# A change to a kernel

A Trainium2 kernel in raw Bass. Each change is traced through the code before it is run; then its result is given, and at the end why.

## The inputs

From the reference program:

~~~python
kernel_name = 'mk_flamingo_gated_d1_seqx_r2_81eb84'
~~~

The reference program's inputs, by name, type and shape:

~~~text
x: float32 [8, 512, 512]
ctx_1024: float32 [8, 512, 512]
g_xattn: float32 [1]
g_ffn: float32 [1]
L0_xattn_Wq_c: float32 [512, 512]
L0_xattn_bq_c: float32 [512]
L0_xattn_Wk_s: float32 [512, 512]
L0_xattn_bk_s: float32 [512]
L0_xattn_Wv_s: float32 [512, 512]
L0_xattn_bv_s: float32 [512]
L0_xattn_Wq_s: float32 [512, 512]
L0_xattn_bq_s: float32 [512]
L0_xattn_Wk_c: float32 [512, 512]
L0_xattn_bk_c: float32 [512]
L0_xattn_Wv_c: float32 [512, 512]
L0_xattn_bv_c: float32 [512]
L0_xattn_Wg: float32 [512, 1024]
L0_xattn_bg: float32 [512]
L0_ffn_router_w: float32 [512, 8]
L0_ffn_router_b: float32 [8]
L0_ffn_expert_w: float32 [8, 512, 512]
L0_ffn_expert_b: float32 [8, 512]
~~~

## The kernel

This version passes the check below. Parts that the changes do not touch are left out, as marked.

~~~python
from contextlib import ExitStack
import concourse.bass as bass
from concourse import mybir
from concourse.alu_op_type import AluOpType as ALU
F32 = mybir.dt.float32
F32R = mybir.dt.float32r
BF16 = mybir.dt.bfloat16
I32 = mybir.dt.int32
ACT = mybir.ActivationFunctionType
AX = mybir.AxisListType.X
P = 128
B, L, H, E = 8, 512, 512, 8
C = H // P
T = L // P
N = B * L
SCALE = float(H) ** -0.5
EPS = 1e-5
HI, LO = 0, 1
PASSES = ((HI, HI), (HI, LO), (LO, HI))
TILES = (N + E * (P - 1)) // P
SLOTS = E * N + TILES * P
EARLY = 20
ROWS, NORMED, PAIR, BIAS, BANK, OUT = 6, 3, 3, 7, 4, 4
LOADS = 4
SP_LOADS = 4
FIRST_LATE = 14
FILLS = 5
LINE = 16
ROWX = H + LINE
PARTS = 3
WG_S, A_X, A_C, CT, XT, WV_S, WV_C, WG_C, PAIRS = range(9)
LATE = (WG_C, WV_S, WV_C, WG_S)
# ... lines 33 to 35 left out
    def __init__(self, sync, scalar, vector, gpsimd, tensor):
        self.sync, self.scalar, self.vector, self.gpsimd, self.tensor = sync, scalar, vector, gpsimd, tensor
def f32(ap):
    return ap.bitcast(F32)
def gated_attention_and_experts(nc, x, ctx_in, g_xattn, g_ffn, Wq_c, bq_c, Wk_s, bk_s, Wv_s, bv_s,
# ... lines 41 to 45 left out
    x1_dram = nc.dram_tensor("x1_rows", (N + 1, ROWX), F32, kind="Internal").ap()
    x1_early = nc.dram_tensor("x1_rows_early", (N - L, ROWX), F32, kind="Internal").ap()
    list_dram = nc.dram_tensor("token_lists", (SLOTS, LINE), I32, kind="Internal").ap()
    with ExitStack() as top:
        def sb(name, shape, dt=F32):
            return top.enter_context(nc.sbuf_tensor(name, shape, dt))
        k = Shared()
        with ExitStack() as scope:
            k.slot_as_f32 = [scope.enter_context(nc.sbuf_tensor(f"slot{i}_as_f32", [P, 2, C, H], F32)) for i in range(9)]
# ... lines 55 to 60 left out
        k.c_col = sb("c_col", [P, 2, C])
        k.bv_col = sb("bv_col", [P, 2, C])
        k.bg_half = sb("bg_half", [P, C])
        k.tanh_g = sb("tanh_g", [P, 2])
        k.router_parts = sb("router_parts", [P, C, PARTS, E], BF16)
# ... lines 66 to 77 left out
        with nc.sbuf_tensor("pairs_as_f32", [P, 2, 2 * C * L], F32) as pairs_as_f32:
            k.pairs_as_f32 = pairs_as_f32
        k.mm_bank, k.tr_bank, k.u_bank = (
            [top.enter_context(nc.psum_tensor(f"{name}{i}", [P, 512], F32)) for i in range(n)]
# ... lines 82 to 84 left out
                                        bq_s=bq_s, Wk_c=Wk_c, bk_c=bk_c, bv_c=bv_c, bg=bg, g_xattn=g_xattn,
                                        g_ffn=g_ffn, router_w=router_w, router_b=router_b))
        with ExitStack() as scope:
            attention = attention_part(nc, scope, top, k, x_rows, c_rows, x1_dram, x1_early, list_dram, expert_w,
                                       (Wg[:, 0:H], Wv_s, Wv_c, Wg[:, H:2 * H]), weights)
        experts = experts_part(nc, top, k, x1_dram, x1_early, list_dram, out_rows, expert_b, attention)
        with nc.Block(no_gpsimd_drain=True) as block:
            @block.sync
            def _(sp):
                attention.sync(sp, weights.sync(sp), experts.sync(sp))
            @block.scalar
            def _(act):
                attention.scalar(act, weights.scalar(act), experts.scalar(act))
            @block.vector
            def _(dve):
                attention.vector(dve, weights.vector(dve), experts.vector(dve))
            @block.gpsimd
            def _(pool):
                attention.gpsimd(pool, weights.gpsimd(pool), experts.gpsimd(pool))
            @block.tensor
            def _(pe):
                attention.tensor(pe, weights.tensor(pe), experts.tensor(pe))
def product(pe, bank, lhsT, rhs, start=True, stop=True, before=lambda c: None):
    n = 0
    for c in range(C):
        before(c)
        for a, b in PASSES:
            last = pe.matmul(bank, lhsT(a, c), rhs(b, c), start=start and n == 0,
                             stop=stop and n == C * len(PASSES) - 1)
            n += 1
    return last
def await_count(engine, carrier, semaphore, count):
    engine.wait_ge(semaphore, count)
    engine.sem_inc(carrier, 1)
SCALED = 3
WARM = 24
WEIGHTS_STEPS = ("WARM", "B", "W", "ACC", "SC", "AC", "A", "AE", "FOLD", "SM")
def opening_steps():
    names = """WARM0 W00 AC00 W01 XS0 AC01 W02 XS1 W03 B0 XN0 XN1 XS2 XS3 AC02 XT0 XT1 XN2 XN3 ACC00 AC03
               AE00 ACC01 AE01 XT2 XT3 AE02 ACC02 AE03 ACC03 W10 SC00 SC01"""
    return [step_of(name) for name in names.split()]
def step_of(name):
    kind = name.rstrip("0123456789")
    digits = [int(x) for x in name[len(kind):]]
    return kind, 0, digits[0] if len(digits) == 2 else 0, digits[-1]
def weights_part(nc, top, k, x1_dram, list_dram, w):
    arena, ident, desk = k.arena, k.ident, k.slot_as_f32[A_C]
    bank, b_bank, row_bank = k.u_bank, k.mm_bank[0], k.mm_bank[0]
    def sem(name):
        return top.enter_context(nc.semaphore(name))
    place = [0]
    def on_desk(n, rows=P):
        place[0] += n
        return desk[0:rows, HI].rearrange("p c h -> p (c h)")[:, place[0] - n:place[0]]
    folded = [[desk[:, LO, 2 * d + i] for i in range(2)] for d in range(2)]
    b_rows, b_cols, ones = on_desk(P, 7 * C), on_desk(4 * C), on_desk(P)
    b_product, b_const = on_desk(2 * C), on_desk(2)
    g_raw, zeros = on_desk(2), on_desk(ROWX // LINE, LINE)
    in_parts = on_desk(3 * C * E).rearrange("p (n c e) -> p n c e", n=3, c=C)
    router_sb, router_rest = in_parts[:, 0], in_parts[:, 1:3]
    rank_i, tile_i, list_i = (on_desk(n).bitcast(I32) for n in (E, TILES, E))
    scaled = [on_desk(H) for _ in range(SCALED)]
    fill_i = k.slot_as_f32[WG_S][:, HI].rearrange("p c h -> p (c h)")[:, 0:SLOTS // P // FILLS * LINE].bitcast(I32)
    raw = [[k.slot_as_f32[WG_C][:, 0], k.slot_as_f32[WG_C][:, 1]],
           [k.slot_as_f32[CT][:, HI], k.slot_as_f32[CT][:, LO]]]
    pair = [[arena[:, WG_S], arena[:, PAIRS]], [arena[:, WV_S], arena[:, WV_C]]]
    raw_loaded, raw_loaded_2 = [sem(f"raw_loaded{c}") for c in range(C)], sem("raw_loaded_of_2")
    b_loaded, small_loaded, filled, drams_filled = sem("b_loaded"), sem("small_loaded"), sem("filled"), sem("drams_filled")
    consts, scalars_ready = sem("consts"), sem("scalars_ready")
    pool_chain, dve_links = sem("w_pool_chain"), sem("w_dve_chain")
    b_tr, b_ready = sem("b_transposed"), sem("b_ready")
    nat_hi, nat_lo = sem("nat_hi"), sem("nat_lo")
    scaled_up, folded_up, folded_col = sem("scaled_up"), sem("folded_up"), sem("folded_col")
    router_split = sem("router_split")
    group_mm, group_hi, group_lo = sem("w_group_mm"), sem("w_group_hi"), sem("w_group_lo")
    fold_mm, fold_read = sem("fold_mm"), sem("fold_read")
    VECTORS = ("bk_s", "bq_c", "bk_c", "bq_s", "bv_s", "bv_c", "bg")
    SMALL = 16 * 5
    def column(d, n, c):
        return b_cols[:, C * (2 * d + n) + c:C * (2 * d + n) + c + 1]
    def sync(sp):
        def load_first(c):
            for i, name in enumerate(("Wq_c", "Wk_s")):
                sp.dma_start(raw[0][i][:, c], w[name][c * P:(c + 1) * P, :]).then_inc(raw_loaded[c], 16)
        def load_second():
            for i, name in enumerate(("Wq_s", "Wk_c")):
                sp.dma_start(raw[1][i], w[name].rearrange("(c p) h -> p c h", p=P)).then_inc(raw_loaded_2, 16)
        def load_small():
            for i, g in enumerate(("g_xattn", "g_ffn")):
                sp.dma_start(g_raw[:, i:i + 1], w[g].partition_broadcast(P),
                             allow_slow_non_contiguous=True).then_inc(small_loaded, 16)
            sp.dma_start(router_sb, w["router_w"].rearrange("(c p) e -> p c e", p=P),
                         allow_slow_non_contiguous=True).then_inc(small_loaded, 16)
            sp.dma_start(k.router_b[:], w["router_b"].partition_broadcast(P)).then_inc(small_loaded, 16)
            sp.wait_ge(filled, 1)
            sp.dma_start(x1_dram[N:N + 1, :].rearrange("o (p n) -> (o p) n", p=LINE), zeros).then_inc(small_loaded, 16)
        return load_first, load_second, load_small
    def scalar(act):
        for i, b in enumerate(VECTORS):
            act.dma_start(b_rows[C * i:C * i + C], w[b].rearrange("(c p) -> c p", p=P)).then_inc(b_loaded, 16)
        evicted, added = [0], [0]
        def run(step):
            kind, _, d, i = step
            if kind == "W":
                if d == 0:
                    act.wait_ge(raw_loaded[i], 32)
                elif i == 0:
                    act.wait_ge(raw_loaded_2, 32)
                for n in range(2):
                    act.activation(pair[d][n][:, HI, i], raw[d][n][:, i], ACT.Copy).then_inc(nat_hi, 1)
            elif kind == "SC":
                for n in range(d + 1):
                    if i == 0 and n == 0 and d == 0:
                        act.wait_ge(b_ready, 1)
                    to = folded[d][n]
                    if i > 0:
                        to = scaled[added[0] % SCALED]
                        if added[0] >= SCALED:
                            act.wait_ge(folded_up, added[0] - SCALED + 1)
                        added[0] += 1
                    act.activation(to, raw[d][n][:, i], ACT.Copy, scale=column(d, n, i)).then_inc(scaled_up, 1)
            elif kind == "SM":
                act.wait_ge(small_loaded, SMALL)
                act.activation(k.tanh_g[:], g_raw, ACT.Tanh).then_inc(scalars_ready, 1)
            elif kind == "FOLD" and i != 1:
                act.wait_ge(fold_read, i + 1)
            elif kind == "AE":
                evicted[0] += 1
                if d == 1 and i == 0:
                    act.wait_ge(router_split, 2 * PARTS - 1)
                act.wait_ge(group_mm, evicted[0])
                act.activation(arena[:, A_X + d, HI, i], bank[i][:], ACT.Copy).then_inc(group_hi, 1)
        def fill_lists(n):
            if n == 0:
                act.wait_ge(filled, 2)
            act.dma_start(list_dram.rearrange("(f p n) o -> f p (n o)", f=FILLS, p=P)[n], fill_i).then_inc(drams_filled, 16)
        def lists_filled():
            act.wait_ge(drams_filled, 16 * FILLS)
        return run, fill_lists, lists_filled
    def gpsimd(pool):
        done = [0]
        def then(ins):
            done[0] += 1
            ins.then_inc(pool_chain, 1)
            pool.wait_ge(pool_chain, done[0])
# ... lines 230 to 242 left out
        then(pool.iota(list_i, pattern=[[N, E]], base=0, channel_multiplier=0))
# ... lines 244 to 249 left out
        def run(step):
            kind, _, d, c = step
            if kind == "SC" and c > 0:
                for i in range(d + 1):
                    n = added[0]
                    if d == 0:
                        pool.wait_ge(scaled_up, c + 1)
                    else:
                        pool.wait_ge(scaled_up, C + 2 * c + i + 1)
                    if c > 1:
                        pool.wait_ge(folded_up, n - d)
                    pool.tensor_tensor(folded[d][i], folded[d][i], scaled[n % SCALED], ALU.add).then_inc(folded_up, 1)
                    added[0] += 1
            elif kind == "FOLD" and c == 2:
                pool.wait_ge(group_mm, C)
                pool.memset(fill_i, N).then_inc(filled, 1)
        def lists_filled():
            pool.wait_ge(drams_filled, 16 * FILLS)
        return run, lists_filled
    def vector(dve):
        links = [0]
        def then(ins):
            links[0] += 1
            ins.then_inc(dve_links, 1)
            dve.wait_ge(dve_links, links[0])
        def split_router():
            rest = router_sb
            for part in range(PARTS):
                dve.tensor_copy(k.router_parts[:, :, part], rest).then_inc(router_split, 1)
                dve.wait_ge(router_split, 2 * part + 1)
                if part < PARTS - 1:
                    dve.tensor_tensor(router_rest[:, part], rest, k.router_parts[:, :, part],
                                      ALU.subtract).then_inc(router_split, 1)
                    dve.wait_ge(router_split, 2 * part + 2)
                    rest = router_rest[:, part]
        def run(step):
            kind, _, d, i = step
            if kind == "B":
                dve.wait_ge(b_tr, 1)
                then(dve.tensor_copy(b_cols, b_bank[:, 0:4 * C]))
                dve.tensor_copy(k.bv_col[:].rearrange("p d c -> p (d c)"), b_bank[:, 4 * C:6 * C])
                dve.tensor_scalar(k.bg_half[:], b_bank[:, 6 * C:7 * C], 0.5, None, ALU.mult).then_inc(b_ready, 1)
                by_direction = b_cols.rearrange("p (d i c) -> p d i c", d=2, i=2)
                product_of = b_product.rearrange("p (d c) -> p d c", d=2)
                then(dve.tensor_tensor(product_of, by_direction[:, :, 0], by_direction[:, :, 1], ALU.mult))
                then(dve.reduce_sum(b_const, product_of, axis=AX))
            elif kind == "ACC":
                dve.wait_ge(raw_loaded[i], 32)
                if i == 0:
                    ins = dve.tensor_scalar(folded[0][1], raw[0][1][:, i], column(0, 1, i), None, ALU.mult)
                else:
                    dve.wait_ge(folded_col, i)
                    ins = dve.scalar_tensor_tensor(folded[0][1], raw[0][1][:, i], column(0, 1, i), folded[0][1],
                                                   ALU.mult, ALU.add)
                ins.then_inc(folded_col, 1)
            elif kind == "W":
                for n in range(2):
                    dve.wait_ge(nat_hi, 8 * d + 2 * i + n + 1)
                    dve.tensor_tensor(pair[d][n][:, LO, i], raw[d][n][:, i], f32(pair[d][n][:, HI, i]),
                                      ALU.subtract).then_inc(nat_lo, 1)
            elif kind == "SM":
                dve.wait_ge(scalars_ready, 1)
                split_router()
            elif kind == "FOLD":
                dve.wait_ge(fold_mm, i + 1)
                if i != 1:
                    ins = dve.tensor_copy(k.c_col[:, i // 2], bank[3][:, 0:C])
                if i != 0:
                    dve.tensor_scalar(k.u_const[:, i // 2:i // 2 + 1], bank[3][:, C:C + 1], SCALE, None, ALU.mult)
                    ins = dve.tensor_copy(k.u_row[:, i // 2], row_bank[:])
                ins.then_inc(fold_read, 1)
                dve.wait_ge(fold_read, i + 1)
            elif kind == "AE":
                dve.wait_ge(group_hi, C * d + i + 1)
                dve.tensor_tensor(arena[:, A_X + d, LO, i], bank[i][:], f32(arena[:, A_X + d, HI, i]),
                                  ALU.subtract).then_inc(group_lo, 1)
        return run
    def tensor(pe):
        def run(step):
            kind, _, d, i = step
            if kind == "B":
                pe.wait_ge(consts, 2)
                pe.wait_ge(b_loaded, 16 * len(VECTORS))
                pe.transpose(b_bank[:, 0:7 * C], b_rows, ident[0:7 * C, 0:7 * C]).then_inc(b_tr, 1)
            elif kind == "AC":
                pe.wait_ge(nat_lo, 2 * i + 2)
                for m in range(C):
                    for n, (a, b) in enumerate(PASSES):
                        last = pe.matmul(bank[m][:], pair[0][0][:, a, i, m * P:(m + 1) * P], pair[0][1][:, b, i],
                                         start=i == 0 and n == 0, stop=i == C - 1 and n == len(PASSES) - 1)
                    if i == C - 1:
                        last.then_inc(group_mm, 1)
            elif kind == "A":
                if i == 0:
                    pe.wait_ge(nat_lo, 16)
                    pe.wait_ge(group_lo, C)
                if i == 3:
                    pe.wait_ge(fold_read, 3)
                product(pe, bank[i][:], lambda a, c: pair[1][0][:, a, c, i * P:(i + 1) * P],
                        lambda b, c: pair[1][1][:, b, c]).then_inc(group_mm, 1)
            elif kind == "FOLD":
                if i == 0:
                    pe.wait_ge(folded_col, C)
                    pe.wait_ge(group_lo, C)
                else:
                    pe.wait_ge(folded_up, (C - 1, 3 * (C - 1))[i - 1])
                    pe.wait_ge(fold_read, i)
                at = i // 2
                if i != 1:
                    for m in range(C):
                        last = pe.matmul(bank[3][:, m:m + 1], folded[at][1][:, m * P:(m + 1) * P], ones[:, 0:1],
                                         start=True, stop=True)
                if i != 0:
                    pe.matmul(bank[3][:, C:C + 1], ones, b_const[:, at:at + 1], start=True, stop=True)
                    last = pe.matmul(row_bank[:], ones, folded[at][0], start=True, stop=True)
                last.then_inc(fold_mm, 1)
            elif kind == "WARM":
                pe.wait_ge(consts, 1)
                for n in range(WARM):
                    pe.transpose(b_bank[:, 0:P], ident[:], ident[:])
        return run
    part = Part(sync, scalar, vector, gpsimd, tensor)
# ... lines 372 to 375 left out
    def one(kind, rel, d, i):
        return [(kind, rel, d, i)]
# ... lines 378 to 422 left out
def steps_of_the_last_gate(cur, load):
    gather = lambda *ns: [("GA", 0, 0, n) for n in ns]
    s = gather(0, 1, 2) + load(16, 17) + cur("U", 1, 3) + [("EL", 0, 0, 6)] + load(18, 19)
    s += cur("GC", 0, 0) + load(20, 21) + cur("ND", 0, 0) + cur("ND", 0, 1)
    s += cur("GC", 0, 1) + load(22, 23) + cur("ND", 0, 2) + cur("ND", 0, 3)
    s += cur("GC", 0, 2) + load(24, 25) + cur("GC", 0, 3) + load(26, 27) + [("EL", 0, 0, 7)] + gather(3, 4)
    s += cur("GS", 0, 0) + [("TN", 0, 0, 0)] + load(28) + cur("GS", 0, 1) + load(29, 30)
    return s + cur("GS", 0, 2) + load(31) + [("TP", 0, 0, 0)] + cur("GS", 0, 3)
IN_PLACES = {("C", 0): (0, 1), ("C", 2): (0, 2), ("X", 2): (0, 3),
             ("C", 1): (1, 1), ("C", 3): (1, 2), ("X", 3): (1, 3),
             ("X", 0): (2, 1), ("X", 1): (2, 2)}
IN_PLACES_FIRST = {("C", 0): (0, 2), ("C", 3): (0, 3), ("C", 1): (1, 3), ("C", 2): (2, 2)}
IN_LOADS = (3, 3, 2)
def steps_after():
    names = """GA5 T0 M0 M1 MX0 MX1 T1 BS0 M2 M3 T2 NM0 BS1 MX2 T3 NT0 NM1 MX3 BS2 T4 NR0 BS3 T5 LG0 LR0 NT1 NM2 NR1
               T6 LG1 LR1 NT2 NM3 NR2 T7 LG2 LR2 NT3 NR3 T8 LG3 LR3 RT0 IW0 T9 RK0 T10 TB3 RS1
               T11 TB4 RS2 T12 TB5 RS3 TB6 LI0"""
    names = names.split() + [f"T{n}" for n in range(13, TILES)] + ["END0"]
    return [(name.rstrip("0123456789"), 0, 0, int(name.lstrip("ABCDEFGHIJKLMNOPQRSTUVWXYZ"))) for name in names]
EXPERTS_STEPS = ("TB", "GA", "IW", "TN", "TP", "T", "LI", "END")
EXPERT_ORDER = (A_X, WV_S, A_C, CT, XT, WV_C, PAIRS, WG_C)
def attention_part(nc, scope, top, k, x_rows, c_rows, x1_dram, x1_early, list_dram, expert_w,
                   late_weights, weights):
    arena, ident, ones_bf, before_bf = k.arena, k.ident, k.ones_bf, k.before_bf
    u_row, u_const, c_col, bv_col = k.u_row, k.u_const, k.c_col, k.bv_col
    bg_half, tanh_g, router_parts = k.bg_half, k.tanh_g, k.router_parts
    rank_of_e, list_end = k.rank_of_e, k.list_end
    minus_half, token_ids, in_tile = k.minus_half, k.token_ids, k.in_tile
    junk, bn_x, mv_x, row_next = k.junk, k.bn_x, k.mv_x, k.row_next
    def sb(name, shape, dt=F32):
        return scope.enter_context(nc.sbuf_tensor(name, shape, dt))
    def sem(name):
        return top.enter_context(nc.semaphore(name))
# ... lines 456 to 479 left out
    def part_of_rows(i, part):
        if part < 2:
            return normed_t[:, part]
        return (normed, diff)[i % 2][:, 0:H // 2].bitcast(BF16).rearrange("p (c t) -> p c t", c=C)
# ... lines 484 to 495 left out
        sem(n) for n in ("tanh_done", "kept_ready", "nd_ready", "nd_used", "mix_done"))
# ... lines 497 to 501 left out
        sem(n) for n in ("shifted", "l_exp_done", "one_hot_ready", "ranks_read", "slots_ready", "gate_ready"))
# ... lines 503 to 513 left out
    def per_dir(b, d, i):
        return 8 * b + 4 * d + i + 1
    def per_batch(b, i):
        return 4 * b + i + 1
    def per_slot(b, t):
        return 2 * b + t // 2 + 1
    def tile(i):
        return slice(i * P, (i + 1) * P)
    def place_of(kind, b, t):
        places = IN_PLACES_FIRST if isinstance(b, int) and b == 0 else IN_PLACES
        return places[kind, t][0]
    def loads_of(kind, b, t):
        places = IN_PLACES_FIRST if isinstance(b, int) and b == 0 else IN_PLACES
        buf, nth = places[kind, t]
        return 16 * (IN_LOADS[buf] * b + nth)
    def x_of(b, t):
        if isinstance(b, int) and b == 0:
            return k.pairs_as_f32[:, 1, t * H:(t + 1) * H]
        return in_tile[:, place_of("X", b, t), 0:H]
    def c_of(b, t):
        if isinstance(b, int) and b == 0 and t == T - 1:
            return k.slot_as_f32[WG_S][:, LO, 0]
        return in_tile[:, place_of("C", b, t), 0:H]
    def x_is_loaded(engine, b, t):
        if isinstance(b, int) and b == 0:
            engine.wait_ge(first_x_loaded[t // 2], 32)
        else:
            engine.wait_ge(in_loaded[place_of("X", b, t)], loads_of("X", b, t))
    def keys_of(d):
        return CT if d == 0 else XT
    def queries_of(d):
        return XT if d == 0 else CT
    def expert_chunk(n):
        return EXPERT_ORDER[n // C], n % C
    slot_of_gs = k.slot_as_f32[WG_S][:].rearrange("p a c h -> p (a c h)")
    def x1_of(b, i):
        if isinstance(b, int) and b == B - 1 and i > 0:
            return slot_of_gs[:, (OUT + i - 1) * H:(OUT + i) * H]
        return x1_tile[:, i % 2]
# ... lines 553 to 556 left out
        elif place in (WV_S, WV_C, XT):
# ... lines 558 to 566 left out
    def tr_bank_of(step):
        kind, rel, d, i = step
        if kind in ("M", "WT") or kind in ("NT", "CT", "XT") and rel == 0:
            return tr_bank[i % 2]
        return tr_bank[0 if kind in ("PT", "RK") else 1]
    IN_MM = ("Q", "V", "S", "G")
    IN_TR = ("PT", "CT", "XT", "M", "NT", "RK", "WT")
    class Banks:
        def __init__(self):
            self.n = 0
        def take(self, step):
# ... lines 578 to 586 left out
            if kind not in IN_MM:
                return None
            self.n += 1
            return mm_bank[(self.n - 1) % 2]
    def wait_readers(pe, b, step):
        kind, rel, d, i = step
# ... lines 593 to 600 left out
        elif kind in ("G", "GS"):
# ... lines 602 to 615 left out
        def rows(b, t):
            return bass.ds(b * L + t * P, P)
        def after_x(b, t):
            await_count(sp, waits_passed_sp, xt_tr, per_batch(b, t))
            await_count(sp, waits_passed_sp, x_dotted, per_batch(b, t))
        def after_c(b, t):
            await_count(sp, waits_passed_sp, ct_tr, per_batch(b, t))
            await_count(sp, waits_passed_sp, c_dotted, per_batch(b, t))
        def load_x(b, t):
            buf = place_of("X", b, t)
            sp.dma_start(in_tile[:, buf, 0:H], x_rows[rows(b, t), :]).then_inc(in_loaded[buf], 16)
        def load_c(b, t):
            buf = place_of("C", b, t)
            sp.dma_start(c_of(b, t), c_rows[rows(b, t), :]).then_inc(in_loaded[buf], 16)
        def load_residual(b, t):
            await_count(sp, waits_passed_sp, x1_stored[t % 2], 16 * (per_slot(b, t) - 1))
            await_count(sp, waits_passed_sp, x1_copied[t % 2], 16 * (per_slot(b, t) - 1))
            await_count(sp, waits_passed_sp, normed_ready, per_batch(b, t) - 2)
            sp.dma_start(x1_tile[:, t % 2], x_rows[rows(b, t), :]).then_inc(res_loaded[t % 2], 16)
        def load_first_residual(b):
            sp.dma_start(x1_tile[:, 0], x_rows[rows(b, 0), :]).then_inc(res_loaded[0], 16)
        def load_residual_after_the_mix(b):
            await_count(sp, waits_passed_sp, mix_done, 4 * b + 4)
            sp.dma_start(x1_tile[:, 1], x_rows[rows(b, 1), :]).then_inc(res_loaded[1], 16)
        def store_x1(b, t, last=False):
            sp.wait_ge(x1_done, per_batch(b, t))
            sp.dma_start(x1_dram[rows(b, t), 0:H], x1_of(b, t)).then_inc(x1_stored[t % 2], 16)
            if not last:
                sp.dma_start(x1_early[rows(b, t), 0:H], x1_of(b, t)).then_inc(x1_copied[t % 2], 16)
        def store_stats(b, last=False):
            def to(dram):
                return dram[bass.ds(b * L, L), H:ROWX].rearrange("(t p) s -> p t s", p=P)
            sp.wait_ge(gate_ready, b + 1)
            sp.wait_ge(normed_ready, 4 * b + 4)
            sp.dma_start(to(x1_dram), stats_lines).then_inc(stats_stored, 16)
            if not last:
                sp.dma_start(to(x1_early), stats_lines).then_inc(stats_copied, 16)
        def end_batch(b):
            store_x1(b, 0)
            store_x1(b, 1)
            load_residual(b, 2)
            load_residual(b, 3)
            store_x1(b, 2)
            store_x1(b, 3)
# ... lines 660 to 675 left out
        def load_rest_of_c(b):
            after_c(b, 0)
            load_c(b, 2)
            after_c(b, 1)
            load_c(b, 3)
        def load_rest_of_x(b):
            after_x(b, 0)
            load_x(b, 1)
            after_c(b, 2)
            load_x(b, 2)
            after_c(b, 3)
            load_x(b, 3)
        load_first, load_second, load_small = weights_run
        def load_first_x(t):
            sp.dma_start(x_of(0, t), x_rows[rows(0, t), :]).then_inc(first_x_loaded[t // 2], 16)
# ... lines 691 to 748 left out
    def tensor(pe, weights_run, experts_run):
        weights_group_lo, weights_router_split = weights.group_lo, weights.router_split
        held = {"mm0": None, "mm1": None, "tr0": None, "tr1": None}
        products = [0]
        def take(b, step, before_loop):
# ... lines 754 to 766 left out
        def transposes(bank, block_of):
            for n in range(4):
                last = pe.transpose(bank[:, tile(n)], block_of(n), ident[:])
            return last
        def run(b, steps):
            here = turn[0]
            for step in steps:
# ... lines 774 to 779 left out
                if kind == "Q":
                    if i == 0 and d == 0:
                        pe.wait_ge(xt_lo, 4 * b + 4)
                    product(pe, bank[:], lambda a, c: arena[:, A_X + d, a, c, tile(i)],
                            lambda p, c: arena[:, queries_of(d), p, c], before=lambda c: (
                                pe.wait_ge(weights_group_lo, C * d + c + 1) if i == 0 and here == 0 else None
                            )).then_inc(q_mm, 1)
                elif kind == "V":
# ... lines 788 to 791 left out
                elif kind == "S":
# ... lines 793 to 796 left out
                    product(pe, bank[:], lambda a, c: q_pair[:, a, c, tile(i)],
                            lambda p, c: arena[:, keys_of(d), p, c],
                            before=lambda c: pe.wait_ge(q_lo, per_dir(b, d, c)) if i == 0 else None
                            ).then_inc(s_mm, 1)
                elif kind == "PT":
# ... lines 802 to 819 left out
                elif kind == "G":
                    def attended_is_there(d):
                        return lambda c: pe.wait_ge(u_lo, per_dir(b, d, c)) if i == 0 else None
                    if here == 0 and i == 0:
                        pe.wait_ge(wt_lo, 4 * C)
# ... lines 825 to 838 left out
                elif kind == "GS":
                    product(pe, bank[:], lambda a, c: arena[:, WG_S, a, c, tile(i)],
                            lambda p, c: q_pair[:, p, c], start=False,
                            before=lambda c: pe.wait_ge(u_lo, per_dir(b, 1, c)) if i == 0 else None
                            ).then_inc(g_mm, 1)
                elif kind == "WT":
# ... lines 845 to 860 left out
                elif kind == "LG":
# ... lines 862 to 871 left out
                    last.then_inc(lg_mm, 1)
                elif kind in WEIGHTS_STEPS:
                    if kind == "FOLD" and i == 1:
                        pe.wait_ge(q_lo, per_dir(0, 0, 2))
                    weights_run(step)
# ... lines 877 to 900 left out
    def scalar(act, weights_run, experts_run):
        banks = Banks()
        run_weights, fill_lists, lists_filled = weights_run
        def run(b, steps, first=False):
            for kind, rel, d, i in steps:
                bb = b + rel
                bank = banks.take((kind, rel, d, i))
                if kind == "Q":
                    act.wait_ge(q_mm, per_dir(b, d, i))
                    if first and d == 0 and i == 0:
                        run_weights(("FOLD", 0, 0, 0))
                    act.activation(q_pair[:, HI, i], bank[:], ACT.Identity,
                                   bias=c_col[:, d, i:i + 1]).then_inc(q_hi, 1)
                elif kind == "V":
                    act.wait_ge(v_mm, per_dir(b, d, i))
                    act.activation(v_pair[:, i % 2, HI], bank[:], ACT.Copy).then_inc(v_hi, 1)
                elif kind == "S":
                    if d == 0 and i == 0 and not first:
                        act.wait_ge(m_tr, 4 * b)
                    act.wait_ge(neg_top_ready, per_dir(b, d, i))
                    act.activation(probs[:, i], bank[:], ACT.Exp, bias=neg_top[:, d, i:i + 1], scale=SCALE,
                                   accum_out=p_sum[:, d, i:i + 1]).then_inc(exp_done, 1)
                elif kind == "PT":
                    act.wait_ge(pt_tr, per_dir(b, d, i))
                    act.activation(pt_pair[:, i % 2, HI], bank[:], ACT.Copy).then_inc(pt_hi, 1)
                elif kind == "U" and i == T - 1:
                    to = c2s_pair if d == 0 else q_pair
                    for m in range(C):
                        act.wait_ge(u_mm, per_dir(b, d, m))
                        act.activation(to[:, HI, m], u_bank[m][:], ACT.Identity,
                                       bias=bv_col[:, d, m:m + 1]).then_inc(u_hi, 1)
                elif kind == "KC":
                    if i == 0:
# ... lines 934 to 942 left out
                    act.activation(kept[i], u_bank[i][:], ACT.Identity,
                                   bias=bv_col[:, 0, i:i + 1]).then_inc(kept_ready, 1)
                elif kind in ("G", "GS"):
                    act.wait_ge(g_mm, per_batch(b, i))
                    act.activation(probs[:, i], bank[:], ACT.Tanh, bias=bg_half[:, i:i + 1],
                                   scale=0.5).then_inc(tanh_done, 1)
                elif kind in ("CT", "XT"):
                    done, hi, to = (ct_tr, ct_hi, CT) if kind == "CT" else (xt_tr, xt_hi, XT)
# ... lines 951 to 954 left out
                    act.activation(arena[:, to, HI, :, tile(i)], bank[:].rearrange("p (c t) -> p c t", c=C),
                                   ACT.Copy).then_inc(hi, 1)
                elif kind == "WT":
                    if C <= i < C + FILLS:
# ... lines 959 to 962 left out
                    act.activation(arena[:, LATE[i // C], HI, :, tile(i % C)],
                                   bank[:].rearrange("p (c t) -> p c t", c=C), ACT.Copy).then_inc(wt_hi, 1)
                elif kind == "XN":
                    act.wait_ge(x_scaled, per_batch(bb, i))
                    rows, stat = x_of(bb, i), mv_x[:, i % 2]
                    act.activation(rows, rows, ACT.Identity, bias=stat[:, 1:2],
                                   scale=stat[:, 2:3]).then_inc(x_normed, 1)
                elif kind == "NM":
                    act.wait_ge(x1_scaled, per_batch(bb, i))
                    if i > 1:
                        act.wait_ge(lg_mm, per_batch(bb, i) - 2)
                    act.activation((normed, diff)[i % 2][:], x1_of(bb, i), ACT.Identity, bias=stats[:, i, 1:2],
                                   scale=stats[:, i, 2:3]).then_inc(normed_ready, 1)
                elif kind == "NT":
                    act.wait_ge(nt_tr, per_batch(bb, i))
                    act.activation(part_of_rows(i, 0), bank[:].rearrange("p (c t) -> p c t", c=C),
                                   ACT.Copy).then_inc(nt_first, 1)
                elif kind == "NR":
                    act.wait_ge(nt_rest, per_batch(bb, i))
                    act.activation(part_of_rows(i, 1), bank[:].rearrange("p (c t) -> p c t", c=C),
                                   ACT.Copy).then_inc(nt_second, 1)
                elif kind == "RK":
                    act.wait_ge(shifted, bb + 1)
# ... lines 986 to 988 left out
                elif kind == "EX":
                    e, c = expert_chunk(i)
                    act.wait_ge(ex_loaded[i // C + (1 if i >= E * C - C // 2 else 0)], 16)
                    act.activation(arena[:, e, HI, c], k.slot_as_f32[e][:, LO, c], ACT.Copy).then_inc(ex_hi, 1)
                elif kind in WEIGHTS_STEPS:
                    run_weights((kind, rel, d, i))
                elif kind in EXPERTS_STEPS:
# ... lines 996 to 1005 left out
    def vector(dve, weights_run, experts_run):
        banks = Banks()
        chain = {"base": 0, "n": 0}
        def then(ins):
            chain["n"] += 1
            ins.then_inc(dve_chain, 1)
            dve.wait_ge(dve_chain, chain["base"] + chain["n"])
        def bn_ready(ins):
            then(ins)
            dve.sem_inc(waits_passed_dve, 1)
        def normalise_rows(b, d, i):
            dve.wait_ge(exp_done, per_dir(b, d, i))
            then(dve.reciprocal(p_sum[:, d, i:i + 1], p_sum[:, d, i:i + 1]))
            dve.tensor_scalar(probs[:, i], probs[:, i], p_sum[:, d, i:i + 1], None,
                              ALU.mult).then_inc(probs_ready, 1)
        def low(to, bank, hi, bias=None):
            if bias is None:
                return dve.tensor_tensor(to, bank, f32(hi), ALU.subtract)
            return dve.scalar_tensor_tensor(to, bank, bias, f32(hi), ALU.add, ALU.subtract)
        def run(b, steps, here_first=False):
            for kind, rel, d, i in steps:
                bb = b + rel
                bank = banks.take((kind, rel, d, i))
                if kind == "Q":
                    if here_first and d == 0 and i == 0:
                        weights_run(("FOLD", 0, 0, 0))
                    dve.wait_ge(q_hi, per_dir(b, d, i))
                    low(q_pair[:, LO, i], bank[:], q_pair[:, HI, i], c_col[:, d, i:i + 1]).then_inc(q_lo, 1)
# ... lines 1034 to 1036 left out
                elif kind == "S":
# ... lines 1038 to 1045 left out
                    then(dve.scalar_tensor_tensor(mx[:, d, i:i + 1], mx[:, d, i:i + 1], SCALE,
                                                  row_const[:, d, i:i + 1], ALU.mult, ALU.add))
                    dve.tensor_tensor(neg_top[:, d, i:i + 1], row_const[:, d, i:i + 1],
                                      mx[:, d, i:i + 1], ALU.subtract).then_inc(neg_top_ready, 1)
# ... lines 1050 to 1056 left out
                elif kind == "U" and i == T - 1:
                    to = c2s_pair if d == 0 else q_pair
                    for m in range(C):
                        dve.wait_ge(u_hi, per_dir(b, d, m))
                        low(to[:, LO, m], u_bank[m][:], to[:, HI, m], bv_col[:, d, m:m + 1]).then_inc(u_lo, 1)
                elif kind in ("G", "GS"):
                    dve.wait_ge(tanh_done, per_batch(b, i))
                    dve.wait_ge(nd_ready, per_batch(b, i))
                    mix = probs[:, i]
                    dve.scalar_tensor_tensor(mix, mix, 1.0, u_bank[i][:], ALU.subtract, ALU.mult).then_inc(nd_used, 1)
                    dve.wait_ge(nd_used, per_batch(b, i))
                    dve.scalar_tensor_tensor(mix, mix, -0.5, kept[i], ALU.mult, ALU.add).then_inc(mix_done, 1)
                elif kind == "ND":
                    dve.wait_ge(kept_ready, per_batch(b, i))
                    dve.scalar_tensor_tensor(u_bank[i][:], u_bank[i][:], bv_col[:, 1, i:i + 1], kept[i],
                                             ALU.add, ALU.subtract).then_inc(nd_ready, 1)
                elif kind in ("CT", "XT"):
# ... lines 1074 to 1102 left out
                elif kind == "MX":
# ... lines 1104 to 1108 left out
                    x1 = x1_of(bb, i)
                    dve.scalar_tensor_tensor(x1, bank[:], tanh_g[:, 0:1], x1, ALU.mult, ALU.add).then_inc(x1_done, 1)
                elif kind == "BS":
                    x1 = x1_of(bb, i)
# ... lines 1113 to 1155 left out
                elif kind == "RK":
# ... lines 1157 to 1168 left out
                    dve.tensor_scalar(stats[:, :, 3], l_max[:], tanh_g[:, 1:2], None,
                                      ALU.mult).then_inc(gate_ready, 1)
        then(dve.memset(stats_flat[:], 0.0))
        run(0, opening_steps() + steps_of_a_batch(True, False), here_first=True)
        done = chain["n"]
        chain.update(n=0)
# ... lines 1175 to 1178 left out
        chain.update(base=done + (B - 2) * DVE_LINKS, n=0)
# ... lines 1180 to 1185 left out
    def gpsimd(pool, weights_run, experts_run):
        chain = {"base": 0, "n": 0}
        def then(ins):
            chain["n"] += 1
            ins.then_inc(pool_chain, 1)
            await_count(pool, waits_passed, pool_chain, chain["base"] + chain["n"])
        def deviation(stat):
            mean, var, rstd = stat[:, 0:1], stat[:, 1:2], stat[:, 2:3]
            then(pool.tensor_scalar(rstd, var, EPS, None, ALU.add))
            then(pool.tensor_tensor(rstd, rstd, minus_half[:], ALU.pow))
            return pool.tensor_scalar(var, mean, rstd, -1.0, ALU.mult, ALU.mult)
        def scatter_list(t):
            pool.indirect_dma_start(
                out=list_dram, out_offset=bass.IndirectOffsetOnAxis(ap=slot_i[:, t:t + 1], axis=0),
                in_=token_ids[:, t:t + LINE], in_offset=None).then_inc(listed, 16)
        def run(b, steps, after=False):
            for kind, rel, d, i in steps:
                bb = b + rel
                if kind == "XS":
                    await_count(pool, waits_passed, x_stats, per_batch(bb, i))
                    deviation(mv_x[:, i % 2]).then_inc(x_scaled, 1)
                elif kind == "BS":
                    await_count(pool, waits_passed, x1_stats, per_batch(bb, i))
                    deviation(stats[:, i]).then_inc(x1_scaled, 1)
                elif kind == "RK":
                    await_count(pool, waits_passed, slots_ready, bb + 1)
                    await_count(pool, waits_passed, ids_ready, bb + 1)
                    for t in range(1 if after else T):
                        scatter_list(t)
                elif kind == "RS":
                    scatter_list(i)
                elif kind == "ID":
                    await_count(pool, waits_passed, listed, 16 * T * (bb + 1))
                    pool.tensor_scalar(token_ids[:], token_ids[:], float(L), None, ALU.add).then_inc(ids_ready, 1)
                elif kind in WEIGHTS_STEPS:
                    run_weights((kind, rel, d, i))
                elif kind in EXPERTS_STEPS:
                    experts_run(kind, i)
# ... lines 1224 to 1228 left out
        chain.update(n=0)
# ... lines 1230 to 1233 left out
        chain.update(base=done + (B - 2) * POOL_LINKS, n=0)
# ... lines 1235 to 1251 left out
DVE_LINKS = 42
POOL_LINKS = 16
def experts_part(nc, top, k, x1_dram, x1_early, list_dram, out_rows, expert_b, attention):
    ident, list_start, list_end, tile_no = k.ident, k.list_start, k.list_end, k.tile_no
    weights = k.arena[:, 1:1 + E]
    def sem(name):
        return top.enter_context(nc.semaphore(name))
    place = [0]
    def in_u(n, dt=F32):
        flat = k.u_row[:].rearrange("p d h -> p (d h)")[:, place[0]:place[0] + n]
        place[0] += n
        return flat.bitcast(dt) if dt != F32 else flat
# ... lines 1264 to 1273 left out
    def pair_in(whole, n):
        return whole[:, 2 * H * n:2 * H * (n + 1)].rearrange("p (a c t) -> p a c t", a=2, c=C)
# ... lines 1276 to 1288 left out
        sem(n) for n in ("rows_normed", "rows_transposed", "rows_hi", "rows_lo", "expert_mm", "bias_added", "y_ready"))
    chain_s = sem("e_chain")
    def sync(sp):
        def load_idx(n):
            start = sp.value_load(start_i[0:1, bass.ds(n, 1)], min_val=0, max_val=SLOTS - P)
            sp.dma_start(idx[:, n:n + 1], list_dram[bass.ds(start, P), 0:1], allow_slow_non_contiguous=True
                         ).then_inc(idx_loaded[n // LOADS], 16)
        def load_late_idx(group):
            first = EARLY + LOADS * group
            for n in range(first, min(first + LOADS, TILES)):
                load_idx(n)
# ... lines 1300 to 1313 left out
        def run(kind, i):
            if kind == "IX":
                if i == 0:
                    sp.wait_ge(starts_ready, 1)
                    sp.wait_ge(attention.listed, 16 * T * (B - 1))
                for n in range(LOADS * i, LOADS * i + LOADS):
                    load_idx(n)
            elif kind == "BIAS":
                sp.wait_ge(experts_ready, 1)
                load_bias(0)
            elif kind == "T":
                if i == 0:
                    load_bias(1)
                    load_bias(2)
                if i == 1:
                    for n in range(3, BIAS):
                        load_bias(n)
                if FIRST_LATE < i:
                    load_late_idx(i - FIRST_LATE)
                if i + BIAS - 1 == EARLY:
                    sp.wait_ge(experts_ready, 2)
                if 0 < i <= TILES - BIAS:
                    load_bias(i + BIAS - 1)
            elif kind == "LI":
                sp.wait_ge(starts_ready, 2)
                sp.wait_ge(attention.listed, 16 * T * B)
                load_late_idx(0)
# ... lines 1341 to 1363 left out
        def scatter(n):
            pool.wait_ge(e_out, n + 1)
            pool.indirect_dma_start(out=out_rows, out_offset=bass.IndirectOffsetOnAxis(ap=idx[:, n:n + 1], axis=0),
                                    in_=y[n % OUT], in_offset=None, bounds_check=N - 1,
                                    oob_is_err=False).then_inc(y_stored[n % OUT], 16)
        def run(kind, i):
            if kind == "GA":
                gather(i)
            elif kind == "IW":
                for n in range(EARLY // LOADS):
                    pool.wait_ge(idx_loaded[n], 16 * LOADS)
            elif kind == "T":
                if ROWS <= i + ROWS - 1 < TILES and i > 0:
                    gather(i + ROWS - 1)
                scatter(i)
            elif kind == "END":
                for n in range(OUT):
                    pool.wait_ge(y_stored[n], 16 * len(range(n, TILES, OUT)))
        return run
    def scalar(act):
        def normalise(n):
            if n == 0:
                act.wait_ge(attention.gc_mm, 1)
            elif n == 2:
                act.wait_ge(attention.g_mm, 4 * B)
            elif n >= NORMED:
                act.wait_ge(e_tr, n - NORMED + 1)
            act.wait_ge(row_loaded[n % ROWS], 16 * (n // ROWS + 1))
            rows = row[n % ROWS]
            act.activation(normed[n % NORMED], rows[:, 0:H], ACT.Identity, bias=rows[:, H + 1:H + 2],
                           scale=rows[:, H + 2:H + 3]).then_inc(e_normed, 1)
        def high(n):
            act.wait_ge(e_tr, n + 1)
            act.activation(n_pair[n % PAIR][:, HI], tr_bank[n % 2][:].rearrange("p (c t) -> p c t", c=C),
                           ACT.Copy).then_inc(e_hi, 1)
        def run(kind, i):
            if kind == "TN":
                normalise(0)
            elif kind == "TP":
                high(0)
                normalise(1)
            elif kind == "T":
                if i + 1 < TILES:
                    high(i + 1)
                if i + 2 < TILES:
                    normalise(i + 2)
        return run
    def vector(dve):
        links = [0]
        def then(ins):
            links[0] += 1
            ins.then_inc(chain_s, 1)
            dve.wait_ge(chain_s, links[0])
        def count_tiles(offset):
            then(dve.tensor_tensor(count, list_end[:], list_start[:], ALU.subtract))
            then(dve.tensor_scalar(count, count, 1.0 / P, offset - 0.5 + 0.5 / P, ALU.mult, ALU.add))
            then(dve.tensor_copy(count_i, count))
            then(dve.tensor_copy(count, count_i))
        def sum_up():
            of, to = count, 0
            for d in (1, 2, 4):
                dve.tensor_copy(sums[:, to, 0:d], of[:, 0:d])
                then(dve.tensor_tensor(sums[:, to, d:E], of[:, d:E], of[:, 0:E - d], ALU.add))
                of, to = sums[:, to], 1 - to
            return of
        def look_up(n, ends, weights):
            e_of, t_of, over = e_of_tile[:, 0:n], t_of_tile[:, 0:n], passed[:, 0:n]
            numbers = tile_no[:, 0:n]
            then(dve.tensor_tensor(over, numbers.unsqueeze(2).to_broadcast([P, n, E]),
                                   ends.unsqueeze(1).to_broadcast([P, n, E]), ALU.is_ge))
            then(dve.reduce_sum(e_of, over, axis=AX))
            then(dve.tensor_tensor(over, over, weights.unsqueeze(1).to_broadcast([P, n, E]), ALU.mult))
            then(dve.reduce_sum(t_of, over, axis=AX))
        def starts_of(first, n):
            e_of, t_of, numbers = e_of_tile[:, 0:n], t_of_tile[:, 0:n], tile_no[:, 0:n]
            then(dve.tensor_tensor(t_of, numbers, t_of, ALU.subtract))
            if first:
                then(dve.tensor_scalar(t_of, t_of, taken[:, 0:1], None, ALU.add))
            then(dve.tensor_scalar(t_of, t_of, float(P), None, ALU.mult))
            then(dve.scalar_tensor_tensor(t_of, e_of, float(N), t_of, ALU.mult, ALU.add))
            dve.tensor_copy(start_i[:, first:first + n], t_of).then_inc(starts_ready, 1)
            then(dve.tensor_scalar(e_of, e_of, E - 1.0, None, ALU.min))
            dve.tensor_copy(expert_i[:, first:first + n], e_of).then_inc(experts_ready, 1)
# ... lines 1447 to 1471 left out
        def low(n):
            dve.wait_ge(e_hi, n + 1)
            pair = n_pair[n % PAIR]
            dve.tensor_tensor(pair[:, LO], tr_bank[n % 2][:].rearrange("p (c t) -> p c t", c=C), f32(pair[:, HI]),
                              ALU.subtract).then_inc(e_lo, 1)
        def add_bias(n):
            dve.wait_ge(bias_loaded[n % BIAS], 16 * (n // BIAS + 1))
            dve.wait_ge(row_loaded[n % ROWS], 16 * (n // ROWS + 1))
            rows, rest = row[n % ROWS], bias[n % BIAS]
            dve.scalar_tensor_tensor(rest, rest, rows[:, H + 3:H + 4], rows[:, 0:H],
                                     ALU.mult, ALU.add).then_inc(e_biased, 1)
        def finish(n):
            dve.wait_ge(e_biased, n + 1)
            dve.wait_ge(e_mm, n + 1)
            if n >= OUT:
                dve.wait_ge(y_stored[n % OUT], 16 * (n // OUT))
            dve.scalar_tensor_tensor(y[n % OUT], y_bank[n % BANK][:], row[n % ROWS][:, H + 3:H + 4], bias[n % BIAS],
                                     ALU.mult, ALU.add).then_inc(e_out, 1)
        def run(kind, i):
            if kind == "TB":
                make_table(i)
            elif kind == "TP":
                low(0)
            elif kind == "T":
                if i + 1 < TILES:
                    low(i + 1)
                add_bias(i)
                finish(i)
        return run
    def tensor(pe):
        def transpose_rows(n):
            pe.wait_ge(e_normed, n + 1)
            if n < 2:
                pe.wait_ge(attention.tanh_done, 4 * B - C + n + 1)
            else:
                pe.wait_ge(e_lo, n - 1)
            for c in range(C):
                last = pe.transpose(tr_bank[n % 2][:, c * P:(c + 1) * P], normed[n % NORMED][:, c * P:(c + 1) * P],
                                    ident[:])
            last.then_inc(e_tr, 1)
        def run(kind, i):
            if kind == "TP":
                transpose_rows(0)
            elif kind == "T":
                if i == 0:
                    pe.wait_ge(experts_ready, 1)
                    pe.wait_ge(attention.ex_lo, E * C)
                if i == EARLY:
                    pe.wait_ge(experts_ready, 2)
                e = pe.value_load(expert_i[0:1, bass.ds(i, 1)], min_val=0, max_val=E - 1)
                if i + 1 < TILES:
                    transpose_rows(i + 1)
                pe.wait_ge(e_lo, i + 1)
                if i < BANK:
                    pe.wait_ge(attention.nd_used, 4 * B - BANK + i + 1)
                else:
                    pe.wait_ge(e_out, i - BANK + 1)
                product(pe, y_bank[i % BANK][:], lambda a, c: n_pair[i % PAIR][:, a, c],
                        lambda b, c: weights[:, bass.ds(e, 1), b, c].rearrange("p o d -> p (o d)")
                        ).then_inc(e_mm, 1)
        return run
    return Part(sync, scalar, vector, gpsimd, tensor)
_INS = ["x", "ctx_1024", "g_xattn", "g_ffn", "L0_xattn_Wq_c", "L0_xattn_bq_c", "L0_xattn_Wk_s", "L0_xattn_bk_s",
# ... lines 1535 to 1537 left out
def kernel(**inputs):
# ... lines 1539 to 1544 left out
    for name in _INS:
        a = _np.ascontiguousarray(inputs[name])
        arrays[f"in_{name}"] = a
        args.append(nc.dram_tensor(f"in_{name}", a.shape, _mybir.dt.from_np(a.dtype), kind="ExternalInput").ap())
    args.append(nc.dram_tensor("out", (B, L, H), _mybir.dt.float32, kind="ExternalOutput").ap())
# ... lines 1550 to 1553 left out
~~~

## The check

Each version is built for the chip and then run in the instruction-level simulator with its race detector on. The run must end, and the outputs must be finite and agree with the reference within bounds. A version can fail by a data race, a semaphore race, a deadlock, NaN or inf, wrong values, a read of memory that it has not written, or a refusal by the build. The simulator fills memory that was never written with NaN and refuses most reads of bytes that still belong to an earlier tile. The race detector takes semaphore waits and drains, with what follows from them, as order. Queue order serves between TensorE's matmuls and transposes, except in the row-tile case below; on another engine it does not order a compute instruction's write after an earlier compute instruction's read, whatever the distance. It also counts as data races, when nothing orders them, two engines on one PSUM bank and 32-partition quadrant, reads included; two matmuls from different row tiles of one tiling mode into one bank and quadrant; and two Pool instructions in which different Q7 cores both read or both write the same 16 partitions, the cores being counted from each operand's start partition. A wait on an engine's compute instruction covers its earlier compute instructions. Most reads of SBUF or PSUM bytes last written under another tensor's name are refused, padding included.

## Change 1, to the kernel above

~~~diff
--- before.py
+++ after.py
@@ -118,10 +118,10 @@
     engine.sem_inc(carrier, 1)
 SCALED = 3
 WARM = 24
-WEIGHTS_STEPS = ("WARM", "B", "W", "ACC", "SC", "AC", "A", "AE", "FOLD", "SM")
+WEIGHTS_STEPS = ("WARM", "B", "BC", "W", "ACC", "SC", "AC", "A", "AE", "FOLD", "SM")
 def opening_steps():
     names = """WARM0 W00 AC00 W01 XS0 AC01 W02 XS1 W03 B0 XN0 XN1 XS2 XS3 AC02 XT0 XT1 XN2 XN3 ACC00 AC03
-               AE00 ACC01 AE01 XT2 XT3 AE02 ACC02 AE03 ACC03 W10 SC00 SC01"""
+               AE00 ACC01 AE01 XT2 XT3 AE02 ACC02 AE03 ACC03 W10 SC00 SC01 BC0"""
     return [step_of(name) for name in names.split()]
 def step_of(name):
     kind = name.rstrip("0123456789")
@@ -153,6 +153,7 @@
     consts, scalars_ready = sem("consts"), sem("scalars_ready")
     pool_chain, dve_links = sem("w_pool_chain"), sem("w_dve_chain")
     b_tr, b_ready = sem("b_transposed"), sem("b_ready")
+    b_rest = sem("b_rest")
     nat_hi, nat_lo = sem("nat_hi"), sem("nat_lo")
     scaled_up, folded_up, folded_col = sem("scaled_up"), sem("folded_up"), sem("folded_col")
     router_split = sem("router_split")
@@ -185,7 +186,11 @@
         evicted, added = [0], [0]
         def run(step):
             kind, _, d, i = step
-            if kind == "W":
+            if kind == "B":
+                act.wait_ge(b_tr, 1)
+                act.activation(k.bv_col[:].rearrange("p d c -> p (d c)"), b_bank[:, 4 * C:6 * C], ACT.Copy)
+                act.activation(k.bg_half[:], b_bank[:, 6 * C:7 * C], ACT.Copy, scale=0.5).then_inc(b_rest, 1)
+            elif kind == "W":
                 if d == 0:
                     act.wait_ge(raw_loaded[i], 32)
                 elif i == 0:
@@ -286,9 +291,9 @@
             kind, _, d, i = step
             if kind == "B":
                 dve.wait_ge(b_tr, 1)
-                then(dve.tensor_copy(b_cols, b_bank[:, 0:4 * C]))
-                dve.tensor_copy(k.bv_col[:].rearrange("p d c -> p (d c)"), b_bank[:, 4 * C:6 * C])
-                dve.tensor_scalar(k.bg_half[:], b_bank[:, 6 * C:7 * C], 0.5, None, ALU.mult).then_inc(b_ready, 1)
+                dve.tensor_copy(b_cols, b_bank[:, 0:4 * C]).then_inc(b_ready, 1)
+                dve.wait_ge(b_ready, 1)
+            elif kind == "BC":
                 by_direction = b_cols.rearrange("p (d i c) -> p d i c", d=2, i=2)
                 product_of = b_product.rearrange("p (d c) -> p d c", d=2)
                 then(dve.tensor_tensor(product_of, by_direction[:, :, 0], by_direction[:, :, 1], ALU.mult))
~~~

### Trace

1. The diff, hunk by hunk.
- Hunk 1: adds the kind "BC" to `WEIGHTS_STEPS` and appends `BC0` to `opening_steps` after `SC01`.
- Hunk 2: declares a new semaphore `b_rest`.
- Hunk 3: ScalarE gains a "B" step. It waits `b_tr >= 1`, reads `b_bank[:, 16:24]` into `k.bv_col` and `b_bank[:, 24:28]` into `k.bg_half` (scale 0.5), and increments `b_rest`.
- Hunk 4: VectorE's "B" step keeps only the copy of `b_bank[:, 0:16]` into `b_cols`, now incrementing `b_ready` and waiting on it. The `b_product` and `b_const` work moves to the new "BC" step. One `dve_links` link is dropped.

2. The new step name. `step_of("BC0")` gives kind "BC" and digits [0], hence `("BC", 0, 0, 0)`. ScalarE, GpSimd and TensorE forward it through `kind in WEIGHTS_STEPS` to weights `run` functions with no "BC" branch, so nothing is emitted there. In TensorE the test `kind == "FOLD" and i == 1` does not match. "BC" is in neither `IN_MM` nor `IN_TR`.
VectorE's forwarding branch and part of `Banks.take` are left out.

3. Legality of the new ScalarE operands. Both read fp32 from PSUM and write fp32 to SBUF. With C = 4 the shapes are `bv_col` [128, 2, 4] flattened to [128, 8] against columns 16:24, and `bg_half` [128, 4] against columns 24:28. The Trainium skill ("PSUM — Partial Sum Buffer") allows ScalarE to read PSUM at a multiple of the element size, and byte offsets 64 and 96 are multiples of 4. `ACT.Copy` with a scale is func(scale · in), which yields 0.5 · bg as the removed `tensor_scalar` did. The printed lines give no ground for a refusal.

4. Who writes the bytes before they are read? TensorE's step is `pe.transpose(b_bank[:, 0:7 * C], b_rows, ident[0:7 * C, 0:7 * C]).then_inc(b_tr, 1)`, covering columns 0:28 on 128 partitions. The earlier `WARM` transposes into `b_bank[:, 0:P]` are TensorE instructions ahead of it in the queue, which the check accepts as order. The increment sits on the transpose itself. Both readers have `wait_ge(b_tr, 1)` directly before the read, so each reads written data and is ordered after the TensorE write.

5. Are the two readers ordered against each other? `b_bank = k.mm_bank[0]` is one [128, 512] fp32 tensor, 2 KiB per partition, so one bank.
- VectorE at `B0`: `dve.wait_ge(b_tr, 1)`, then `dve.tensor_copy(b_cols, b_bank[:, 0:4 * C]).then_inc(b_ready, 1)`. It covers partitions 0 to 127, all four quadrants.
- ScalarE at `B0`: `act.wait_ge(b_tr, 1)`, then two activations on `b_bank[:, 4 * C:6 * C]` and `b_bank[:, 6 * C:7 * C]`, on the same four quadrants.
Both are released by `b_tr` going from 0 to 1.

An edge from VectorE's copy to ScalarE's reads needs ScalarE to wait, before its "B" step, on something incremented at or after that copy. ScalarE's steps before `B0` are `W00` to `W03`, which wait `raw_loaded[i] >= 32`, a DMA count. The first ScalarE wait on `b_ready` is `act.wait_ge(b_ready, 1)` at `SC00`, near the end of the opening list. Its next VectorE-derived wait, `x_scaled` at `XN0`, also comes after the reads, and it follows from `XS0`, which precedes `B0`. An indirect path through `b_tr` is excluded: VectorE's copy itself waits on `b_tr`, so `b_tr` cannot follow from it.

An edge the other way needs VectorE to wait on `b_rest` or a later ScalarE increment before its copy. `b_rest` appears only in its declaration and its increment, and a local name of `weights_part` new in this diff has no waiter in unchanged lines. VectorE's waits before `B0` on ScalarE are `nat_hi`, up to 8·0 + 2·3 + 1 + 1 = 8 at `W03`. That count covers ScalarE's `W03` activations, which are issued before its "B" reads.

The columns are disjoint (0:16 against 16:28) and both accesses are reads. The check counts two engines on one bank and quadrant as a race, reads included. The same PSUM page of the Trainium skill states that a ScalarE read with a VectorE read on one bank and quadrant collides even on disjoint columns. The pair is unordered in the semaphore graph on every schedule, which makes it a data race at `B0`.

6. The next TensorE write into `mm_bank[0]`. It is either `row_bank` in FOLD with i = 1 or the first "Q" product. The Q product at i = 0, d = 0 has `pe.wait_ge(xt_lo, 4 * b + 4)` and waits on `weights_group_lo`. `group_lo` comes from VectorE's "AE" step, which sits after its "B" copy and after `dve.wait_ge(group_hi, ...)`. `group_hi` comes from ScalarE's "AE" activation, issued after its "B" reads. A wait on an engine's compute instruction covers its earlier compute instructions, so both readers finish before that write. FOLD 0 waits `group_lo >= C` in the same way, and later FOLDs queue behind it. The bank's reuse is ordered.

7. Readers of `bv_col` and `bg_half`, now written by ScalarE. VectorE's `low(...)` at "U" reads `bv_col` after `dve.wait_ge(u_hi, ...)`, a later ScalarE increment, and "ND" after `kept_ready`. ScalarE's own reads at "U", "KC" and "G" follow waits such as `group_mm`, `q_mm` and `u_mm`. `q_mm` follows from `group_lo` and thus `group_hi`, a ScalarE increment after "B". These reads are covered through that chain.

8. `b_cols` and the semaphores. `b_ready` still receives one increment, now with two waiters at value 1, so no wait is ambiguous. VectorE's wait on it orders `ACC00` and "BC" after the copy, and ScalarE's `SC00` keeps its wait. `dve_links` is counted by `links[0]`, so the removed link only shifts "BC" to values 1 and 2. Every wait remains reachable: `b_tr` depends on `consts` and `b_loaded` only.

9. `b_const`, now written at `BC0`. TensorE reads it in FOLD with i = 1, `pe.matmul(bank[3][:, C:C + 1], ones, b_const[:, at:at + 1], ...)`, after `pe.wait_ge(fold_read, i)`. `fold_read` reaches 1 in VectorE's FOLD 0, run inside the first "Q" step of `steps_of_a_batch`, which follows the opening steps ending in `BC0`. That increment covers the `reduce_sum`, so the later position is still early enough.

10. Weighing. Steps 2 to 4 show no build refusal or unwritten read, and steps 6 to 9 close on printed waits. Step 5 does not close: the ScalarE and VectorE reads of `mm_bank[0]` share all four quadrants, both hang on `b_tr >= 1` alone, and `b_rest` has no waiter. This arises early in the opening steps and holds on every schedule. The forecast is a PSUM bank conflict reported as a data race.

Verdict before the run: it fails with a data race (chance of passing: 3 in 100).

### Result

The version failed with a data race.

~~~text
PsumBankConflict: PSUM bank conflict (core 0): Activation READ(mm0) and the earlier DVE READ(mm0) both use PSUM bank 0, partitions 0-31, and nothing orders them: the earlier instruction is DVE instruction #14 and engine Activation is only synchronized with DVE instructions through #5.
Prior Instruction I-2472 : DVE TensorCopy wait:S[b_transposed]>=1 out=[dt.float32@slot2_as_f32_set+128:[[4096, 128], [1, 16]]] in=[dt.float32@mm0_set:[[512, 128], [1, 16]]]  update:S[b_ready]++1
Current Instruction I-1574 : ACT Activation wait:S[b_transposed]>=1 out=[dt.float32@bv_col_set:[[8, 128], [1, 8]]] in=[dt.float32@mm0_set+16:[[512, 128], [1, 8]], 0, 1, 0] func=ActivationFunctionType.Copy 
~~~

## Trying a fix

Step 5 found this: I-1574 is its ScalarE `bv_col` read of mm0, and I-2472, DVE #14, is the `b_cols` copy; ScalarE knows DVE only through #5. ScalarE's "B" must wait for that copy, and `b_ready`, incremented by it, supplies the edge for both activations.

~~~diff
--- before.py
+++ after.py
@@ -188,5 +188,5 @@
             kind, _, d, i = step
             if kind == "B":
-                act.wait_ge(b_tr, 1)
+                act.wait_ge(b_ready, 1)
                 act.activation(k.bv_col[:].rearrange("p d c -> p (d c)"), b_bank[:, 4 * C:6 * C], ACT.Copy)
                 act.activation(k.bg_half[:], b_bank[:, 6 * C:7 * C], ACT.Copy, scale=0.5).then_inc(b_rest, 1)
~~~

The copy increments `b_ready` after its own `b_tr` wait, so one wait orders both ScalarE reads after the transpose and the copy. No cycle shows: VectorE's printed waits before `B0` need only ScalarE's `W` activations, issued earlier. `b_ready` keeps one increment, and `group_hi` still covers the reads before mm0 is rewritten. The remaining risk is a second fault that the first hid, in left-out uses of `bv_col` or `bg_half`. Chance of passing: 91 in 100.

The patched version passed the check.

The pass confirms that `act.wait_ge(b_ready, 1)` supplies the missing order; it was not run on a chip. The patch cures the fault and keeps the split of the work and the move to "BC". It gives up the overlap of the two engines' reads of `mm0`, which the rule forbids in any case. `b_rest` is still incremented with no waiter and could go. The feared second fault did not show.

## Why change 1 failed

The deciding rule is that two engines may not use one PSUM bank and 32-partition quadrant unordered, reads and disjoint columns included. The check and the Trainium skill ("PSUM — Partial Sum Buffer") agree on it. In the original kernel all three reads ran on VectorE, so no second engine read the bank there.

The fault could also show on a chip: by that page, overlapping reads raise `PSUM_COLLISION` and mostly return wrong data. Whether these short reads overlap in time on a chip was not tested.

The trace in hindsight. Step 5 decided it, naming the reported pair and the rule.

Step 8 needs a correction in "`b_tr` depends on `consts` and `b_loaded` only". TensorE runs `AC00` and `AC01` before `B0`, so the transpose also follows `nat_lo >= 2` and `nat_lo >= 4`. This is likely how ScalarE is synchronized through #5, and it stops short of the copy.

Step 2's doubt about left-out forwarding and `Banks.take` is settled by the patched version: it keeps "BC" as the only writer of `b_const` and passes. Step 5's list of VectorE waits skipped left-out "XS" lines, and the message confirms that no order exists. Steps 6 and 9 rested on the left-out `steps_of_a_batch`; the failed run could not confirm them, and the pass of the patched version agrees with them.

To carry over. When two engines access one PSUM bank and 32-partition quadrant, as when its evacuation is split between ScalarE and VectorE, check that semaphore waits, direct or through a chain over other engines, put one access after the other. A shared wait on the producer and disjoint columns do not separate two engines on the same bank and quadrant.
